# A change to a kernel

A Trainium2 kernel in raw Bass. Each change is traced through the code before it is run; then its result is given, and at the end why.

## The kernel

This version passes the check below. Parts that the changes do not touch are left out, as marked.

~~~python
import math
from contextlib import ExitStack
import numpy as np
import concourse.bass as bass
from concourse import mybir
def macaron_kernel(nc, x, W_in, b_in, conv_w, conv_b, W_xp, b_xp, W_dt, b_dt, A_log, D_skip, W_out, b_out,
                   alpha, beta, Wg, W1, W2, W3, Ws1, Ws2, Ws3, out):
    F32, BF16, U32 = mybir.dt.float32, mybir.dt.bfloat16, mybir.dt.uint32
    ALU, ACT = mybir.AluOpType, mybir.ActivationFunctionType
    BATCH, LEN, C = x.shape
    E, _, H = W1.shape
    HS = Ws1.shape[1]
    DI = W_in.shape[1] // 2
    NS = A_log.shape[1]
    TAPS = conv_w.shape[2]
    P = 128
    NSEQ = 2
    TG = NSEQ * LEN
    TILES = TG // P
    G = BATCH // NSEQ
    HALVES = DI // P
    EH = E * H
    NCHUNK = -(-(EH + HS) // P)
    ECHUNK = EH // P
    LAST = EH + HS - (NCHUNK - 1) * P
    SLOTS = NS * HALVES
    PAD = TAPS - 1
    LN_EPS, STD_EPS = 1e-5, 1e-6
    PARTS = 3
    KP = 32 * PARTS
    ORDER = list(range(ECHUNK, NCHUNK)) + list(range(ECHUNK))
    def rows(j):
        return LAST if j == NCHUNK - 1 else P
    PLAN = {
        1: ["gate_y"], 2: ["outproj"], 3: ["x1n", "outT"], 4: ["resid_ln"], 5: ["ln_scale"], 6: ["ln_out"],
        7: ["stats1"], 8: ["norm1"], 9: ["xT1"], 10: ["logits1"], 11: ["route1"], 12: ["weights1"], 13: ["wT1"],
        14: ["stats0"], 15: ["norm0"], 16: ["yT0"], 17: ["addy0", "xT0"], 18: ["stats2", "logits0"],
        19: ["norm2", "route0"], 20: ["xT2", "weights0"], 21: ["in0"], 22: ["in1"], 23: ["conv0", "in2"],
        24: ["conv1", "in3"], 25: ["wT0"], 26: ["dt0"], 27: ["dt1"], 28: ["xproj"], 29: ["bcparts", "delta"],
        30: ["bcT"], 31: ["yT1", "addy1"],
    }
    UP0, UP1 = 0, 15
    MISC_ENTRY = ["xT0", "logits0", "wT0"]
    MISC_LEAD = ["yT0", "xT2", "in0", "in1", "in2", "in3", "dt0", "dt1", "xproj", "bcT"]
    MISC_TAIL = ["outproj", "outT", "xT1", "logits1", "wT1", "yT1"]
    def enters(k):
        return not isinstance(k, int) or 0 <= k + 2 < G
    def lead(k):
        return not isinstance(k, int) or 0 <= k + 1 < G
    def scans(k):
        return not isinstance(k, int) or 0 <= k < G
    def tail(k):
        return not isinstance(k, int) or k >= 1
    def misc_list(k):
        names = (enters(k) * MISC_ENTRY) + (lead(k) * MISC_LEAD) + (tail(k) * MISC_TAIL)
        return [n for s in range(SLOTS) for n in PLAN.get(s, []) if n in names]
    def before(k, names_of):
        if isinstance(k, int):
            return sum(len(names_of(i)) for i in range(-2, k))
        return sum(len(names_of(i)) for i in range(-2, 1)) + (k - 1) * len(names_of(1))
    def turn(k, name):
        return before(k, misc_list) + misc_list(k).index(name) + 1
    def turn_last(k, name):
        after = misc_list(k - 1 if isinstance(k, int) else 0)
        return before(k, misc_list) - (len(after) - 1 - after.index(name))
    def ffn_no(k, f):
        if isinstance(k, int) and k < 1:
            return k + 1
        if isinstance(k, int) and k >= G - 1:
            return 2 * (G - 1) + (k - (G - 1))
        return 2 * k + f
    def route_no(k, step):
        return ffn_no(k, 1) if step.endswith("1") else ffn_no(k + 1, 0)
    def fcount(k, f, per, n):
        return ffn_no(k, f) * per + n
    def f_parity(k, f):
        return ffn_no(k, f) % 2 if isinstance(k, int) else f
    def up_unit(k, slot):
        if UP0 <= slot < UP0 + NCHUNK and lead(k):
            return 0, slot - UP0
        if UP1 <= slot < UP1 + NCHUNK and tail(k):
            return 1, slot - UP1
        return None
    def gate_unit(k, slot):
        return up_unit(k, slot - 1) if slot else None
    def back_unit(k, slot):
        return up_unit(k, slot - 2) if slot > 1 else None
    def iterations(engine, body):
        body(-2, 0)
        body(-1, 1)
        body(0, 0)
        with engine.Fori(1, G - 3, 2) as k:
            body(k, 1)
            body(k + 1, 0)
        for k in range(G - 3, G + 1):
            body(k, k % 2)
    ctx = ExitStack()
    with ctx:
        def sb(name, shape, dt=F32):
            return ctx.enter_context(nc.sbuf_tensor(name, shape, dt))
        def pb(name, shape=(P, TG)):
            return ctx.enter_context(nc.psum_tensor(name, list(shape), F32))
        def sem(name):
            return ctx.enter_context(nc.semaphore(name))
        XS = 4
        xres = sb("xres", [P, XS, TILES, C])
        up_w = sb("up_w", [P, 2, EH + HS])
# ... lines 108 to 121 left out
        a_neg = sb("a_neg", [P, HALVES, NS])
# ... lines 123 to 127 left out
        sel_bc = sb("sel_bc", [KP, 2 * NS, P], BF16)
        sel_w = sb("sel_w", [KP, ECHUNK, P], BF16)
# ... lines 130 to 143 left out
        xnT = [sb(f"xnT{f}", [P, TG]) for f in range(3)]
# ... lines 145 to 158 left out
        wT = [sb(f"wT{f}", [KP, TG], BF16) for f in range(2)]
        NSILU = 4
        silu = sb("silu", [P, NSILU, TG])
        mid = sb("mid", [P, 2, TG])
        gated = sb("gated", [P, NSILU, TG])
# ... lines 164 to 170 left out
        delta = [sb(f"delta{i}", [P, HALVES, TG]) for i in range(2)]
        du = [sb(f"du{i}", [P, HALVES, TG]) for i in range(2)]
        bc = sb("bc", [P, TILES, 2 * NS])
        bcrem = sb("bcrem", [P, TILES, 2 * NS])
        bcrem2 = sb("bcrem2", [P, TILES, 2 * NS])
        bcparts = sb("bcparts", [P, TILES, KP], BF16)
        bcT = [sb(f"bcT{i}", [KP, TG], BF16) for i in range(2)]
        NA, NB, NH, NC = 8, 2, 4, 4
        decay = sb("decay", [P, NA, NSEQ, LEN])
        dbx = sb("dbx", [P, NB, TG])
        hist = sb("hist", [P, NH, TG])
        crow = sb("crow", [P, NC, TG])
        prod = sb("prod", [P, 2, TG])
        yacc = [sb(f"yacc{i}", [P, HALVES, TG]) for i in range(2)]
        yg = sb("yg", [P, HALVES, TG])
        oT = sb("oT", [P, TG])
        rtok = sb("rtok", [P, TILES, C])
        ps_h1 = [pb("ps_h1a"), pb("ps_h1b")]
        ps_h2, ps_wb, ps_y, ps_b, ps_c, ps_m = (pb(n) for n in ("ps_h2", "ps_wb", "ps_y", "ps_b", "ps_c", "ps_m"))
        consts_loaded = sem("consts_loaded")
        consts_made = sem("consts_made")
        a_exped = sem("a_exped")
        a_ready = sem("a_ready")
        pads_zero = sem("pads_zero")
# ... lines 195 to 201 left out
        drop_ready = sem("drop_ready")
        edrop_ready = sem("edrop_ready")
        wparts_ready = sem("wparts_ready")
        h1_full, h2_full = sem("h1_full"), sem("h2_full")
        silu_done, mid_done, gate_done, down_done = sem("silu_done"), sem("mid_done"), sem("gate_done"), sem("down_done")
        y_taken = sem("y_taken")
        xin_ready, conv_ready, xconv_ready = sem("xin_ready"), sem("conv_ready"), sem("xconv_ready")
        zs_ready, logterm_ready, softplus_chain = sem("zs_ready"), sem("logterm_ready"), sem("softplus_chain")
        delta_ready, du_ready, bcparts_ready = sem("delta_ready"), sem("du_ready"), sem("bcparts_ready")
        decay_ready, b_full, c_full, crow_ready = sem("decay_ready"), sem("b_full"), sem("c_full"), sem("crow_ready")
        dbx_done, scan_done, prod_done, acc_done = sem("dbx_done"), sem("scan_done"), sem("prod_done"), sem("acc_done")
# ... lines 213 to 216 left out
        class Chain:
            def __init__(self, engine, sem, per, number):
                self.engine, self.sem, self.per, self.at, self.n = engine, sem, per, number * per, 0
            def link(self, ins):
                self.n += 1
                ins.then_inc(self.sem, 1)
                self.engine.wait_ge(self.sem, self.at + self.n)
            def end(self):
                assert self.n == self.per, (self.n, self.per)
        N_CONSTS, N_MADE = 22, 19
        ROUTE_LINKS, FIN_LINKS = 13, 7
        block = ctx.enter_context(nc.Block())
        @block.sync
        def _(sp):
            def load(g, slot):
                sp.dma_start(xres[:, slot, :, :],
                             x[bass.ds(g * NSEQ, NSEQ)].rearrange("b (t p) c -> p (b t) c", p=P)).then_inc(x_loaded, 16)
            def store(g, slot, k):
                sp.wait_ge(misc_taken, turn(k, "yT1"))
                sp.wait_ge(x_loaded, 16 * min(g + XS, G) if isinstance(k, int) else 16 * (g + XS))
                sp.dma_start(out[bass.ds(g * NSEQ, NSEQ)].rearrange("b (t p) c -> p (b t) c", p=P),
                             xres[:, slot, :, :]).then_inc(x_stored, 16)
                sp.wait_ge(x_stored, 16 * (g + 1))
            for g in range(XS):
                load(g, g)
                sp.wait_ge(x_loaded, 16 * (g + 1))
            with sp.Fori(1, G - XS + 1) as k:
                store(k - 1, (k - 1) % XS, k)
                load(k - 1 + XS, (k - 1) % XS)
            for k in range(G - XS + 1, G + 1):
                store(k - 1, (k - 1) % XS, k)
        @block.gpsimd
        def _(pool):
            made = 0
            def made_one(ins):
                nonlocal made
                made += 1
                ins.then_inc(consts_made, 1)
                pool.wait_ge(consts_made, made)
# ... lines 256 to 278 left out
            def power(dst, src, exponent, ready, done, value):
                pool.wait_ge(ready, value)
                nc.gpsimd.tensor_tensor(dst, src, exponent, ALU.pow).then_inc(done, 1)
            def body(k, odd):
                for slot in range(SLOTS):
                    for step in PLAN.get(slot, []):
                        if step == "stats0" and enters(k):
                            power(rstd[0][:], varp[:, 0, :], pow_mhalf[:], var_ready[0], rstd_ready[0], k + 3)
                        elif step == "stats1" and tail(k):
                            power(rstd[1][:], varp[:, 1, :], pow_mhalf[:], var_ready[1], rstd_ready[1], k)
                        elif step == "stats2" and lead(k):
                            power(rstd1[:, 1 - odd, :], varp[:, 2, :], pow_mhalf[:], var_ready[2],
                                  rstd_ready[2], k + 2)
                        elif step == "resid_ln" and tail(k):
                            power(stdr[:, 0, :], varp[:, 3, :], pow_half[:], var_ready[3], rstd_ready[3], k)
                        elif (step == "route0" and enters(k)) or (step == "route1" and tail(k)):
                            n = route_no(k, step) + 1
                            pool.wait_ge(drop_ready, n)
                            nc.gpsimd.tensor_tensor(edrop[:], euler[:], drop[:], ALU.pow).then_inc(edrop_ready, 1)
                    if scans(k):
                        s, half = divmod(slot, HALVES)
                        m = SLOTS * k + slot
                        pool.wait_ge(scan_done, m + 1)
                        pool.wait_ge(crow_ready, NS * k + s + 1)
                        if s == 0:
                            nc.gpsimd.tensor_tensor(yacc[odd][:, half, :],
                                                    hist[:, slot % NH, :], crow[:, s % NC, :], ALU.mult
                                                    ).then_inc(prod_done, 1)
                        else:
                            if slot > 3 or not isinstance(k, int) or k > 0:
                                pool.wait_ge(acc_done, (SLOTS - HALVES) * k + slot - 3)
                            nc.gpsimd.tensor_tensor(prod[:, slot % 2, :], hist[:, slot % NH, :], crow[:, s % NC, :],
                                                    ALU.mult).then_inc(prod_done, 1)
                        if slot > HALVES:
                            accumulate(k, odd, slot - 1)
                        if slot == SLOTS - 1:
                            accumulate(k, odd, slot)
            def accumulate(k, odd, slot):
                half = slot % HALVES
                pool.wait_ge(prod_done, SLOTS * k + slot + 1)
                if slot >= 2 * HALVES:
                    pool.wait_ge(acc_done, (SLOTS - HALVES) * k + slot - HALVES - 1)
                y = yacc[odd][:, half, :]
                nc.gpsimd.tensor_tensor(y, y, prod[:, slot % 2, :], ALU.add).then_inc(acc_done, 1)
            iterations(pool, body)
        @block.scalar
        def _(act):
            n_const = 0
            def const(dst, src):
                nonlocal n_const
                n_const += 1
                act.dma_start(dst, src).then_inc(consts_loaded, 16)
            with nc.allow_non_contiguous_dma(reason="small constants in column form"):
                const(a_log[:], A_log.rearrange("(h p) s -> p h s", p=P))
# ... lines 333 to 353 left out
            assert n_const == N_CONSTS, n_const
            act.wait_ge(consts_loaded, 16 * n_const)
            nc.scalar.activation(a_exp[:], a_log[:], ACT.Exp).then_inc(a_exped, 1)
            act.wait_ge(a_ready, 1)
            act.wait_ge(pads_zero, 5)
            def take(k, name):
                act.wait_ge(misc_full, turn(k, name))
            def decays(g, par, units):
                for slot in units:
                    s, half = divmod(slot, HALVES)
                    m = SLOTS * g + slot
                    if slot >= NA or not isinstance(g, int) or g > 0:
                        act.wait_ge(scan_done, m - NA + 1)
                    if slot == 0:
                        act.wait_ge(delta_ready, g + 1)
                    d = delta[par][:, half, :].rearrange("p (b t) -> p b t", b=NSEQ)
                    nc.scalar.activation(decay[:, slot % NA, :, 1:LEN], d[:, :, 1:LEN], ACT.Exp,
                                         scale=a_neg[:, half, s:s + 1]).then_inc(decay_ready, 1)
            def copy_c(g, s):
                act.wait_ge(c_full, NS * g + s + 1)
                if s >= NC or not isinstance(g, int) or g > 0:
                    act.wait_ge(prod_done, SLOTS * g + HALVES * (s - NC + 1))
                nc.scalar.activation(crow[:, s % NC, :], ps_c[:], ACT.Copy).then_inc(crow_ready, 1)
            def body(k, odd):
                nxt = 1 - odd
                for slot in range(SLOTS):
                    if slot == SLOTS - 1 and lead(k):
                        copy_c(k + 1, 0)
                    elif slot % HALVES and scans(k) and slot < SLOTS - 1:
                        copy_c(k, (slot + 1) // HALVES)
                    u = up_unit(k, slot)
                    if u is not None:
                        f, pos = u
                        r = rows(ORDER[pos])
                        n = fcount(k, f, NCHUNK, pos)
                        act.wait_ge(h1_full, n + 1)
                        if not isinstance(n, int) or n >= NSILU:
                            act.wait_ge(gate_done, n - NSILU + 1)
                        place = (pos + NCHUNK * f_parity(k, f)) % NSILU
                        nc.scalar.activation(silu[0:r, place, :], ps_h1[pos % 2][0:r, :],
                                             ACT.Silu).then_inc(silu_done, 1)
                    for step in PLAN.get(slot, []):
                        if step == "xT0" and enters(k) or step == "xT1" and tail(k) or step == "xT2" and lead(k):
                            take(k, step)
                            nc.scalar.activation(xnT[int(step[2])][:], ps_m[:], ACT.Copy).then_inc(misc_taken, 1)
                        elif step == "wT0" and enters(k) or step == "wT1" and tail(k):
                            take(k, step)
                            nc.scalar.activation(wT[int(step[2])][:], ps_m[0:KP, 0:TG // 2].bitcast(BF16),
                                                 ACT.Copy).then_inc(misc_taken, 1)
                        elif step == "bcT" and lead(k):
                            take(k, step)
                            nc.scalar.activation(bcT[nxt][:], ps_m[0:KP, 0:TG // 2].bitcast(BF16),
                                                 ACT.Copy).then_inc(misc_taken, 1)
                        elif step == "yT0" and lead(k) or step == "yT1" and tail(k):
                            f = int(step[2])
                            act.wait_ge(down_done, fcount(k, f, NCHUNK, NCHUNK))
                            nc.scalar.activation(yT[f][:], ps_y[:], ACT.Copy).then_inc(y_taken, 1)
                        elif step == "outproj" and tail(k):
                            take(k, step)
# ... lines 413 to 426 left out
                        elif step in ("conv0", "conv1") and lead(k):
                            half = int(step[4])
                            act.wait_ge(conv_ready, HALVES * (k + 1) + half + 1)
                            nc.scalar.activation(xconv[nxt][:, half, :],
                                                 conv[:, half, :, :].rearrange("p b t -> p (b t)"), ACT.Silu,
                                                 bias=conv_b_c[:, half:half + 1]).then_inc(xconv_ready, 1)
                        elif step in ("dt0", "dt1") and lead(k):
# ... lines 434 to 437 left out
                            if half == HALVES - 1:
                                act.wait_ge(misc_taken, turn(k, "dt1"))
                                chain = Chain(act, softplus_chain, 2, k + 1)
                                chain.link(nc.scalar.activation(dtmp[:], dpre[:], ACT.Abs))
# ... lines 442 to 444 left out
                    if slot == SLOTS - 1 and lead(k):
                        decays(k + 1, nxt, range(NA // 2))
                    elif slot % 4 == 0 and slot + 4 < SLOTS and scans(k):
                        decays(k, odd, range(slot + 4, slot + 8))
            iterations(act, body)
        @block.vector
        def _(dve):
            nc.vector.memset(xin[:, :, :, 0:PAD], 0.0).then_inc(pads_zero, 1)
            nc.vector.memset(decay[:, :, :, 0:1], 0.0).then_inc(pads_zero, 1)
            nc.vector.memset(wparts[:], 0.0).then_inc(pads_zero, 1)
            nc.vector.memset(bcparts[:], 0.0).then_inc(pads_zero, 1)
            dve.wait_ge(a_exped, 1)
            nc.vector.tensor_scalar(a_neg[:], a_exp[:], -1.0, None, ALU.mult).then_inc(a_ready, 1)
            nc.vector.memset(mid[:], 0.0).then_inc(pads_zero, 1)
            dve.wait_ge(consts_loaded, 16 * N_CONSTS)
            dve.wait_ge(consts_made, N_MADE)
            dve.wait_ge(pads_zero, 5)
            def plain_wait():
                dve.wait_ge(pads_zero, 5)
            def statistics(src, which, agg, signal_n, number, scale, shift):
                chain = Chain(dve, dve_stats, 2, number)
                for t in range(TILES):
                    ins = nc.vector.bn_stats(bnst[:, which, t, :], src[:, t, :])
                chain.link(ins)
                nc.vector.memset(carrier[:], 0.0)
                for t in range(TILES):
                    ins = nc.vector.bn_aggr(agg[:, t, :], bnst[:, which, t, :])
                chain.link(ins)
                chain.end()
                nc.vector.tensor_scalar(varp[:, which, :], agg[:, :, 1], scale, shift, ALU.mult, ALU.add
                                        ).then_inc(var_ready[which], 1)
            STATS = {"stats0": 0, "stats1": 1, "stats2": 2, "resid_ln": 3}
            def stats_list(k):
                there = {"stats0": enters(k), "stats1": tail(k), "stats2": lead(k), "resid_ln": tail(k)}
                return [STATS[n] for s in range(SLOTS) for n in PLAN.get(s, []) if there.get(n)]
            def stats_no(k, which):
                return before(k, stats_list) + stats_list(k).index(which)
            def normalise(dst, src, agg, inv):
                for t in range(TILES):
                    ins = nc.vector.tensor_scalar(dst[:, t, :], src[:, t, :], agg[:, t, 0:1], inv[:, t:t + 1],
                                                  ALU.subtract, ALU.mult)
                return ins
            def split(chain, whole, rem, rem2, parts, width):
                hi, md, lo = (parts[:, :, 32 * q:32 * q + width] for q in range(PARTS))
                chain.link(nc.vector.tensor_copy(hi, whole))
                chain.link(nc.vector.tensor_tensor(rem, whole, hi, ALU.subtract))
                chain.link(nc.vector.tensor_copy(md, rem))
                chain.link(nc.vector.tensor_tensor(rem2, rem, md, ALU.subtract))
                return nc.vector.tensor_copy(lo, rem2)
            route_chain = fin_chain = None
            def input_term(g, par, slot):
                s, half = divmod(slot, HALVES)
                dve.wait_ge(b_full, NS * g + s + 1)
                if slot == 0:
                    dve.wait_ge(du_ready, g + 1)
                nc.vector.tensor_tensor(dbx[:, slot % NB, :], du[par][:, half, :], ps_b[:], ALU.mult
                                        ).then_inc(dbx_done, 1)
            def body(k, odd):
                nonlocal route_chain, fin_chain
                nxt = 1 - odd
                entering, ahead, behind = (k + 2) % XS, (k + 1) % XS, (k - 1) % XS if tail(k) else 0
                for slot in range(SLOTS):
                    d = gate_unit(k, slot)
                    if d is not None:
# ... lines 509 to 513 left out
                        dve.wait_ge(silu_done, n + 1)
                        dve.wait_ge(h2_full, n + 1)
                        if j >= ECHUNK:
                            if not isinstance(n, int) or n >= NSILU:
                                dve.wait_ge(down_done, n - NSILU + 1)
                            nc.vector.tensor_tensor(gated[0:r, place, :], silu[0:r, place, :], ps_h2[0:r, :],
                                                    ALU.mult).then_inc(gate_done, 1)
                        else:
                            nc.vector.tensor_tensor(mid[:, pos % 2, :], silu[:, place, :], ps_h2[:], ALU.mult
                                                    ).then_inc(mid_done, 1)
                    if scans(k):
                        m = SLOTS * k + slot
                        dve.wait_ge(dbx_done, m + 1)
                        dve.wait_ge(decay_ready, m + 1)
                        if slot >= NH or not isinstance(k, int) or k > 0:
                            dve.wait_ge(prod_done, m - NH + 1)
                        nc.vector.tensor_tensor_scan(hist[:, slot % NH, :],
                                                     decay[:, slot % NA, :, :].rearrange("p b t -> p (b t)"),
                                                     dbx[:, slot % NB, :], 0.0, ALU.mult, ALU.add
                                                     ).then_inc(scan_done, 1)
                    if d is not None and j < ECHUNK:
                        dve.wait_ge(mid_done, fcount(k, f, ECHUNK, pos - (NCHUNK - ECHUNK) + 1))
                        if not isinstance(n, int) or n >= NSILU:
                            dve.wait_ge(down_done, n - NSILU + 1)
                        nc.vector.tensor_tensor(gated[:, place, :], mid[:, pos % 2, :], ps_wb[:], ALU.mult
                                                ).then_inc(gate_done, 1)
                    for step in PLAN.get(slot, []):
                        if step == "stats0" and enters(k):
# ... lines 542 to 606 left out
                        elif step in ("conv0", "conv1") and lead(k):
# ... lines 608 to 618 left out
                            chain.end()
                            ins.then_inc(conv_ready, 1)
                        elif step == "delta" and lead(k):
                            dve.wait_ge(logterm_ready, k + 2)
# ... lines 623 to 627 left out
                        elif step == "bcparts" and lead(k):
                            dve.wait_ge(misc_full, turn(k, "xproj"))
                            nc.vector.tensor_tensor(
                                bc[:], ps_m[:, 0:TILES * 2 * NS].rearrange("p (t n) -> p t n", t=TILES),
                                b_xp_b[:].unsqueeze(1).to_broadcast([P, TILES, 2 * NS]), ALU.add
                            ).then_inc(misc_taken, 1)
                            dve.wait_ge(misc_taken, turn(k, "xproj"))
                            chain = Chain(dve, dve_bc, 4, k + 1)
                            split(chain, bc[:], bcrem[:], bcrem2[:], bcparts, 2 * NS).then_inc(bcparts_ready, 1)
                            chain.end()
                        elif step == "gate_y" and tail(k):
                            dve.wait_ge(acc_done, (SLOTS - HALVES) * k)
                            chain = Chain(dve, dve_fin, FIN_LINKS, k - 1)
                            for half in range(HALVES):
                                ins = nc.vector.scalar_tensor_tensor(yg[:, half, :], xconv[nxt][:, half, :],
                                                                     d_c[:, half:half + 1], yacc[nxt][:, half, :],
                                                                     ALU.mult, ALU.add)
                            chain.link(ins)
                            nc.vector.tensor_tensor(yg[:], yg[:], zs[nxt][:], ALU.mult).then_inc(yg_ready, 1)
                            fin_chain = chain
                        elif step == "x1n" and tail(k):
# ... lines 649 to 652 left out
                        elif step == "resid_ln" and tail(k):
                            dve.wait_ge(misc_full, turn(k, "outT"))
                            r2 = rtok[:].rearrange("p t c -> p (t c)")
                            nc.vector.tensor_tensor(r2, r2, ps_m[:], ALU.add).then_inc(misc_taken, 1)
                            plain_wait()
                            dve.wait_ge(misc_taken, turn(k, "outT"))
# ... lines 659 to 672 left out
                        elif step == "ln_out" and tail(k):
                            nc.vector.tensor_tensor(xres[:, behind, :, :], xres[:, behind, :, :], rtok[:], ALU.add
                                                    ).then_inc(x_added, 1)
                    if slot == SLOTS - 1 and lead(k):
                        input_term(k + 1, nxt, 0)
                    elif slot < SLOTS - 1 and scans(k):
                        input_term(k, odd, slot + 1)
            iterations(dve, body)
        @block.tensor
        def _(pe):
            pe.wait_ge(consts_loaded, 16 * N_CONSTS)
            pe.wait_ge(consts_made, N_MADE)
            def claim(k, name):
                n = turn(k, name) - 1
                if not isinstance(n, int) or n > 0:
                    pe.wait_ge(misc_taken, n)
            def to_rows(src, width, idn, dst):
                for t in range(TILES):
                    ins = nc.tensor.transpose(dst[0:width, t * P:(t + 1) * P], src[:, t, :] if len(src.shape) == 3
                                              else src[:, t * P:(t + 1) * P], idn[:])
                return ins
            def rows_bc(g, par, s):
                if s or not isinstance(g, int) or g > 0:
                    pe.wait_ge(dbx_done, SLOTS * g + HALVES * s)
                    pe.wait_ge(crow_ready, NS * g + s)
                nc.tensor.matmul(ps_b[:], sel_bc[:, s, :], bcT[par][:], start=True, stop=True).then_inc(b_full, 1)
                nc.tensor.matmul(ps_c[:], sel_bc[:, NS + s, :], bcT[par][:], start=True, stop=True
                                 ).then_inc(c_full, 1)
            def body(k, odd):
                nxt = 1 - odd
                for slot in range(SLOTS):
                    if slot == SLOTS - 1 and lead(k):
                        pe.wait_ge(misc_taken, turn(k, "bcT"))
                        rows_bc(k + 1, nxt, 0)
                    elif slot % HALVES and scans(k) and slot < SLOTS - 1:
                        rows_bc(k, odd, (slot + 1) // HALVES)
                    u = up_unit(k, slot)
                    if u is not None:
                        f, pos = u
# ... lines 712 to 714 left out
                        if pos == 0:
                            pe.wait_ge(misc_taken, turn(k, "xT1") if f else turn_last(k, "xT0"))
                        if not isinstance(n, int) or n >= 2:
                            pe.wait_ge(silu_done, n - 1)
                        nc.tensor.matmul(ps_h1[pos % 2][0:r, :], up_w[:, 0, j * P:j * P + r], xnT[f][:],
                                         start=True, stop=True).then_inc(h1_full, 1)
                    d = back_unit(k, slot)
                    if d is not None:
                        fd, posd = d
                        jd = ORDER[posd]
                        rd = rows(jd)
                        pe.wait_ge(gate_done, fcount(k, fd, NCHUNK, posd + 1))
                        if posd == 0 and (not isinstance(k, int) or k >= 0):
                            pe.wait_ge(y_taken, ffn_no(k, fd))
                        nc.tensor.matmul(ps_y[:], down_w[0:rd, jd, :], gated[0:rd, (posd + NCHUNK * f_parity(k, fd)) % NSILU, :], start=(posd == 0),
                                         stop=(posd == NCHUNK - 1)).then_inc(down_done, 1)
                    if u is not None:
                        if not isinstance(n, int) or n >= 1:
                            pe.wait_ge(gate_done, n)
                        if j < ECHUNK:
                            if j == 0:
                                pe.wait_ge(misc_taken, turn(k, "wT1") if f else turn_last(k, "wT0"))
                            nc.tensor.matmul(ps_wb[:], sel_w[:, j, :], wT[f][:], start=True, stop=True)
                        nc.tensor.matmul(ps_h2[0:r, :], up_w[:, 1, j * P:j * P + r], xnT[f][:],
                                         start=True, stop=True).then_inc(h2_full, 1)
                    for step in PLAN.get(slot, []):
                        if step == "xT0" and enters(k) or step == "xT1" and tail(k) or step == "xT2" and lead(k):
                            f = int(step[2])
                            pe.wait_ge(norm_ready[f], (k + 3, k, k + 2)[f])
                            claim(k, step)
                            to_rows(xn[f], P, ident, ps_m).then_inc(misc_full, 1)
                        elif step == "logits0" and enters(k) or step == "logits1" and tail(k):
                            f = int(step[6])
                            claim(k, step)
                            for t in range(TILES):
                                ins = nc.tensor.matmul(ps_m[:, t * E:(t + 1) * E], xnT[f][:, t * P:(t + 1) * P],
                                                       wg[:], start=True, stop=True)
                            ins.then_inc(misc_full, 1)
                        elif step == "wT0" and enters(k) or step == "wT1" and tail(k):
                            pe.wait_ge(wparts_ready, route_no(k, step) + 1)
                            claim(k, step)
                            to_rows(wparts, KP, ident_bf, ps_m[:, 0:TG // 2].bitcast(BF16)).then_inc(misc_full, 1)
                        elif step == "bcT" and lead(k):
                            pe.wait_ge(bcparts_ready, k + 2)
                            claim(k, step)
                            to_rows(bcparts, KP, ident_bf, ps_m[:, 0:TG // 2].bitcast(BF16)).then_inc(misc_full, 1)
                        elif step == "yT0" and lead(k) or step == "yT1" and tail(k):
                            f = int(step[2])
                            pe.wait_ge(y_taken, ffn_no(k, f) + 1)
                            claim(k, step)
                            to_rows(yT[f], P, ident, ps_m).then_inc(misc_full, 1)
                        elif step in ("in0", "in1", "in2", "in3") and lead(k):
                            c = int(step[2])
# ... lines 768 to 770 left out
                        elif step in ("dt0", "dt1") and lead(k):
                            c = int(step[2])
                            pe.wait_ge(xconv_ready, HALVES * (k + 2))
                            claim(k, step)
                            for half in range(HALVES):
                                ins = nc.tensor.matmul(ps_m[:], w_dt[:, half, c * P:(c + 1) * P],
                                                       xconv[nxt][:, half, :], start=(half == 0),
                                                       stop=(half == HALVES - 1))
                            ins.then_inc(misc_full, 1)
                        elif step == "xproj" and lead(k):
                            claim(k, step)
# ... lines 782 to 798 left out
_INS = ["x", "W_in", "b_in", "conv_w", "conv_b", "W_xp", "b_xp", "W_dt", "b_dt", "A_log", "D_skip", "W_out", "b_out",
        "alpha", "beta"]
_FFN = ["Wg", "W1", "W2", "W3", "Ws1", "Ws2", "Ws3"]
def kernel(**inputs):
# ... lines 803 to 806 left out
    for name in [f"L0_attn_{n}" for n in _INS] + [f"L0_ffn_{n}" for n in _FFN]:
        a = np.ascontiguousarray(inputs[name])
        arrays[name] = a
        args.append(nc.dram_tensor(name, a.shape, mybir.dt.from_np(a.dtype), kind="ExternalInput").ap())
    shape = arrays["L0_attn_x"].shape
    out = nc.dram_tensor("out", shape, mybir.dt.float32, kind="ExternalOutput").ap()
# ... lines 813 to 816 left out
~~~

## The check

Each version is built for the chip and then run in the instruction-level simulator with its race detector on. The run must end, and the outputs must be finite and agree with the reference within bounds. A version can fail by a data race, a semaphore race, a deadlock, NaN or inf, wrong values, a read of memory that it has not written, or a refusal by the build. The simulator fills memory that was never written with NaN and refuses most reads of bytes that still belong to an earlier tile. The race detector takes semaphore waits and drains, with what follows from them, as order. Queue order serves between TensorE's matmuls and transposes, except in the row-tile case below; on another engine it does not order a compute instruction's write after an earlier compute instruction's read, whatever the distance. It also counts as data races, when nothing orders them, two engines on one PSUM bank and 32-partition quadrant, reads included; two matmuls from different row tiles of one tiling mode into one bank and quadrant; and two Pool instructions in which different Q7 cores both read or both write the same 16 partitions, the cores being counted from each operand's start partition. A wait on an engine's compute instruction covers its earlier compute instructions. Most reads of SBUF or PSUM bytes last written under another tensor's name are refused, padding included.

## Change 1, to the kernel above

~~~diff
--- before.py
+++ after.py
@@ -23,7 +23,8 @@
     NCHUNK = -(-(EH + HS) // P)
     ECHUNK = EH // P
     LAST = EH + HS - (NCHUNK - 1) * P
-    SLOTS = NS * HALVES
+    SLOTS = 2 * NS
+    DI_TG = HALVES * TG
     PAD = TAPS - 1
     LN_EPS, STD_EPS = 1e-5, 1e-6
     PARTS = 3
@@ -36,8 +37,8 @@
         7: ["stats1"], 8: ["norm1"], 9: ["xT1"], 10: ["logits1"], 11: ["route1"], 12: ["weights1"], 13: ["wT1"],
         14: ["stats0"], 15: ["norm0"], 16: ["yT0"], 17: ["addy0", "xT0"], 18: ["stats2", "logits0"],
         19: ["norm2", "route0"], 20: ["xT2", "weights0"], 21: ["in0"], 22: ["in1"], 23: ["conv0", "in2"],
-        24: ["conv1", "in3"], 25: ["wT0"], 26: ["dt0"], 27: ["dt1"], 28: ["xproj"], 29: ["bcparts", "delta"],
-        30: ["bcT"], 31: ["yT1", "addy1"],
+        24: ["conv1", "in3"], 25: ["dt0"], 26: ["dt1"], 27: ["xproj"], 28: ["bcparts", "wT0"],
+        29: ["delta", "bcT"], 31: ["yT1", "addy1"],
     }
     UP0, UP1 = 0, 15
     MISC_ENTRY = ["xT0", "logits0", "wT0"]
@@ -175,18 +176,19 @@
         bcrem2 = sb("bcrem2", [P, TILES, 2 * NS])
         bcparts = sb("bcparts", [P, TILES, KP], BF16)
         bcT = [sb(f"bcT{i}", [KP, TG], BF16) for i in range(2)]
-        NA, NB, NH, NC = 8, 2, 4, 4
-        decay = sb("decay", [P, NA, NSEQ, LEN])
-        dbx = sb("dbx", [P, NB, TG])
-        hist = sb("hist", [P, NH, TG])
+        NA, NC = 4, 4
+        decay = sb("decay", [P, NA, HALVES, NSEQ, LEN])
+        dbx = sb("dbx", [P, 2, HALVES, TG])
+        hist = sb("hist", [P, 2, HALVES, TG])
         crow = sb("crow", [P, NC, TG])
-        prod = sb("prod", [P, 2, TG])
+        prod = sb("prod", [P, 2, HALVES, TG])
         yacc = [sb(f"yacc{i}", [P, HALVES, TG]) for i in range(2)]
         yg = sb("yg", [P, HALVES, TG])
         oT = sb("oT", [P, TG])
         rtok = sb("rtok", [P, TILES, C])
         ps_h1 = [pb("ps_h1a"), pb("ps_h1b")]
-        ps_h2, ps_wb, ps_y, ps_b, ps_c, ps_m = (pb(n) for n in ("ps_h2", "ps_wb", "ps_y", "ps_b", "ps_c", "ps_m"))
+        ps_h2 = [pb("ps_h2a"), pb("ps_h2b")]
+        ps_wb, ps_y, ps_bc, ps_m = (pb(n) for n in ("ps_wb", "ps_y", "ps_bc", "ps_m"))
         consts_loaded = sem("consts_loaded")
         consts_made = sem("consts_made")
         a_exped = sem("a_exped")
@@ -202,7 +204,7 @@
         drop_ready = sem("drop_ready")
         edrop_ready = sem("edrop_ready")
         wparts_ready = sem("wparts_ready")
-        h1_full, h2_full = sem("h1_full"), sem("h2_full")
+        h1_full, h2_full, wb_full = sem("h1_full"), sem("h2_full"), sem("wb_full")
         silu_done, mid_done, gate_done, down_done = sem("silu_done"), sem("mid_done"), sem("gate_done"), sem("down_done")
         y_taken = sem("y_taken")
         xin_ready, conv_ready, xconv_ready = sem("xin_ready"), sem("conv_ready"), sem("xconv_ready")
@@ -295,31 +297,29 @@
                             n = route_no(k, step) + 1
                             pool.wait_ge(drop_ready, n)
                             nc.gpsimd.tensor_tensor(edrop[:], euler[:], drop[:], ALU.pow).then_inc(edrop_ready, 1)
-                    if scans(k):
-                        s, half = divmod(slot, HALVES)
-                        m = SLOTS * k + slot
-                        pool.wait_ge(scan_done, m + 1)
+                    if scans(k) and slot % 2 == 0:
+                        s = slot // 2
+                        c_all = crow[:, s % NC, :].unsqueeze(1).to_broadcast([P, HALVES, TG])
+                        pool.wait_ge(scan_done, NS * k + s + 1)
                         pool.wait_ge(crow_ready, NS * k + s + 1)
                         if s == 0:
-                            nc.gpsimd.tensor_tensor(yacc[odd][:, half, :],
-                                                    hist[:, slot % NH, :], crow[:, s % NC, :], ALU.mult
+                            nc.gpsimd.tensor_tensor(yacc[odd][:], hist[:, s % 2, :, :], c_all, ALU.mult
                                                     ).then_inc(prod_done, 1)
                         else:
-                            if slot > 3 or not isinstance(k, int) or k > 0:
-                                pool.wait_ge(acc_done, (SLOTS - HALVES) * k + slot - 3)
-                            nc.gpsimd.tensor_tensor(prod[:, slot % 2, :], hist[:, slot % NH, :], crow[:, s % NC, :],
-                                                    ALU.mult).then_inc(prod_done, 1)
-                        if slot > HALVES:
-                            accumulate(k, odd, slot - 1)
-                        if slot == SLOTS - 1:
-                            accumulate(k, odd, slot)
-            def accumulate(k, odd, slot):
-                half = slot % HALVES
-                pool.wait_ge(prod_done, SLOTS * k + slot + 1)
-                if slot >= 2 * HALVES:
-                    pool.wait_ge(acc_done, (SLOTS - HALVES) * k + slot - HALVES - 1)
-                y = yacc[odd][:, half, :]
-                nc.gpsimd.tensor_tensor(y, y, prod[:, slot % 2, :], ALU.add).then_inc(acc_done, 1)
+                            if s > 2 or not isinstance(k, int) or k > 0:
+                                pool.wait_ge(acc_done, (NS - 1) * k + s - 2 + (s == 1))
+                            nc.gpsimd.tensor_tensor(prod[:, s % 2, :, :], hist[:, s % 2, :, :], c_all, ALU.mult
+                                                    ).then_inc(prod_done, 1)
+                        if s > 1:
+                            accumulate(k, odd, s - 1)
+                        if s == NS - 1:
+                            accumulate(k, odd, s)
+            def accumulate(k, odd, s):
+                pool.wait_ge(prod_done, NS * k + s + 1)
+                if s > 1:
+                    pool.wait_ge(acc_done, (NS - 1) * k + s - 1)
+                nc.gpsimd.tensor_tensor(yacc[odd][:], yacc[odd][:], prod[:, s % 2, :, :], ALU.add
+                                        ).then_inc(acc_done, 1)
             iterations(pool, body)
         @block.scalar
         def _(act):
@@ -358,29 +358,29 @@
             act.wait_ge(pads_zero, 5)
             def take(k, name):
                 act.wait_ge(misc_full, turn(k, name))
-            def decays(g, par, units):
-                for slot in units:
-                    s, half = divmod(slot, HALVES)
-                    m = SLOTS * g + slot
-                    if slot >= NA or not isinstance(g, int) or g > 0:
-                        act.wait_ge(scan_done, m - NA + 1)
-                    if slot == 0:
+            def decays(g, par, states):
+                for s in states:
+                    if s >= NA or not isinstance(g, int) or g > 0:
+                        act.wait_ge(scan_done, NS * g + s - NA + 1)
+                    if s == 0:
                         act.wait_ge(delta_ready, g + 1)
-                    d = delta[par][:, half, :].rearrange("p (b t) -> p b t", b=NSEQ)
-                    nc.scalar.activation(decay[:, slot % NA, :, 1:LEN], d[:, :, 1:LEN], ACT.Exp,
-                                         scale=a_neg[:, half, s:s + 1]).then_inc(decay_ready, 1)
+                    for half in range(HALVES):
+                        d = delta[par][:, half, :].rearrange("p (b t) -> p b t", b=NSEQ)
+                        ins = nc.scalar.activation(decay[:, s % NA, half, :, 1:LEN], d[:, :, 1:LEN], ACT.Exp,
+                                                   scale=a_neg[:, half, s:s + 1])
+                    ins.then_inc(decay_ready, 1)
             def copy_c(g, s):
                 act.wait_ge(c_full, NS * g + s + 1)
                 if s >= NC or not isinstance(g, int) or g > 0:
-                    act.wait_ge(prod_done, SLOTS * g + HALVES * (s - NC + 1))
-                nc.scalar.activation(crow[:, s % NC, :], ps_c[:], ACT.Copy).then_inc(crow_ready, 1)
+                    act.wait_ge(prod_done, NS * g + s - NC + 1)
+                nc.scalar.activation(crow[:, s % NC, :], ps_bc[:], ACT.Copy).then_inc(crow_ready, 1)
             def body(k, odd):
                 nxt = 1 - odd
                 for slot in range(SLOTS):
-                    if slot == SLOTS - 1 and lead(k):
+                    if slot == SLOTS - 2 and lead(k):
                         copy_c(k + 1, 0)
-                    elif slot % HALVES and scans(k) and slot < SLOTS - 1:
-                        copy_c(k, (slot + 1) // HALVES)
+                    elif slot % 2 == 0 and scans(k) and slot < SLOTS - 2:
+                        copy_c(k, slot // 2 + 1)
                     u = up_unit(k, slot)
                     if u is not None:
                         f, pos = u
@@ -445,12 +445,12 @@
                     if slot == SLOTS - 1 and lead(k):
                         decays(k + 1, nxt, range(NA // 2))
                     elif slot % 4 == 0 and slot + 4 < SLOTS and scans(k):
-                        decays(k, odd, range(slot + 4, slot + 8))
+                        decays(k, odd, range(slot // 2 + 2, slot // 2 + 4))
             iterations(act, body)
         @block.vector
         def _(dve):
             nc.vector.memset(xin[:, :, :, 0:PAD], 0.0).then_inc(pads_zero, 1)
-            nc.vector.memset(decay[:, :, :, 0:1], 0.0).then_inc(pads_zero, 1)
+            nc.vector.memset(decay[:, :, :, :, 0:1], 0.0).then_inc(pads_zero, 1)
             nc.vector.memset(wparts[:], 0.0).then_inc(pads_zero, 1)
             nc.vector.memset(bcparts[:], 0.0).then_inc(pads_zero, 1)
             dve.wait_ge(a_exped, 1)
@@ -492,12 +492,12 @@
                 chain.link(nc.vector.tensor_tensor(rem2, rem, md, ALU.subtract))
                 return nc.vector.tensor_copy(lo, rem2)
             route_chain = fin_chain = None
-            def input_term(g, par, slot):
-                s, half = divmod(slot, HALVES)
+            def input_term(g, par, s):
                 dve.wait_ge(b_full, NS * g + s + 1)
-                if slot == 0:
+                if s == 0:
                     dve.wait_ge(du_ready, g + 1)
-                nc.vector.tensor_tensor(dbx[:, slot % NB, :], du[par][:, half, :], ps_b[:], ALU.mult
+                nc.vector.tensor_tensor(dbx[:, s % 2, :, :], du[par][:],
+                                        ps_bc[:].unsqueeze(1).to_broadcast([P, HALVES, TG]), ALU.mult
                                         ).then_inc(dbx_done, 1)
             def body(k, odd):
                 nonlocal route_chain, fin_chain
@@ -516,23 +516,29 @@
                         if j >= ECHUNK:
                             if not isinstance(n, int) or n >= NSILU:
                                 dve.wait_ge(down_done, n - NSILU + 1)
-                            nc.vector.tensor_tensor(gated[0:r, place, :], silu[0:r, place, :], ps_h2[0:r, :],
+                            nc.vector.tensor_tensor(gated[0:r, place, :], silu[0:r, place, :], ps_h2[pos % 2][0:r, :],
                                                     ALU.mult).then_inc(gate_done, 1)
                         else:
-                            nc.vector.tensor_tensor(mid[:, pos % 2, :], silu[:, place, :], ps_h2[:], ALU.mult
+                            nc.vector.tensor_tensor(mid[:, pos % 2, :], silu[:, place, :], ps_h2[pos % 2][:], ALU.mult
                                                     ).then_inc(mid_done, 1)
-                    if scans(k):
-                        m = SLOTS * k + slot
-                        dve.wait_ge(dbx_done, m + 1)
-                        dve.wait_ge(decay_ready, m + 1)
-                        if slot >= NH or not isinstance(k, int) or k > 0:
-                            dve.wait_ge(prod_done, m - NH + 1)
-                        nc.vector.tensor_tensor_scan(hist[:, slot % NH, :],
-                                                     decay[:, slot % NA, :, :].rearrange("p b t -> p (b t)"),
-                                                     dbx[:, slot % NB, :], 0.0, ALU.mult, ALU.add
-                                                     ).then_inc(scan_done, 1)
+                    if slot == SLOTS - 1:
+                        if lead(k):
+                            input_term(k + 1, nxt, 0)
+                    elif scans(k) and slot % 2:
+                        input_term(k, odd, slot // 2 + 1)
+                    if scans(k) and slot % 2 == 0:
+                        s = slot // 2
+                        dve.wait_ge(dbx_done, NS * k + s + 1)
+                        dve.wait_ge(decay_ready, NS * k + s + 1)
+                        if s > 1 or not isinstance(k, int) or k > 0:
+                            dve.wait_ge(prod_done, NS * k + s - 1)
+                        nc.vector.tensor_tensor_scan(hist[:, s % 2, :, :].rearrange("p h t -> p (h t)"),
+                                                     decay[:, s % NA, :, :, :].rearrange("p h b t -> p (h b t)"),
+                                                     dbx[:, s % 2, :, :].rearrange("p h t -> p (h t)"), 0.0,
+                                                     ALU.mult, ALU.add).then_inc(scan_done, 1)
                     if d is not None and j < ECHUNK:
                         dve.wait_ge(mid_done, fcount(k, f, ECHUNK, pos - (NCHUNK - ECHUNK) + 1))
+                        dve.wait_ge(wb_full, fcount(k, f, ECHUNK, pos - (NCHUNK - ECHUNK) + 1))
                         if not isinstance(n, int) or n >= NSILU:
                             dve.wait_ge(down_done, n - NSILU + 1)
                         nc.vector.tensor_tensor(gated[:, place, :], mid[:, pos % 2, :], ps_wb[:], ALU.mult
@@ -636,7 +642,7 @@
                             split(chain, bc[:], bcrem[:], bcrem2[:], bcparts, 2 * NS).then_inc(bcparts_ready, 1)
                             chain.end()
                         elif step == "gate_y" and tail(k):
-                            dve.wait_ge(acc_done, (SLOTS - HALVES) * k)
+                            dve.wait_ge(acc_done, (NS - 1) * k)
                             chain = Chain(dve, dve_fin, FIN_LINKS, k - 1)
                             for half in range(HALVES):
                                 ins = nc.vector.scalar_tensor_tensor(yg[:, half, :], xconv[nxt][:, half, :],
@@ -673,10 +679,6 @@
                         elif step == "ln_out" and tail(k):
                             nc.vector.tensor_tensor(xres[:, behind, :, :], xres[:, behind, :, :], rtok[:], ALU.add
                                                     ).then_inc(x_added, 1)
-                    if slot == SLOTS - 1 and lead(k):
-                        input_term(k + 1, nxt, 0)
-                    elif slot < SLOTS - 1 and scans(k):
-                        input_term(k, odd, slot + 1)
             iterations(dve, body)
         @block.tensor
         def _(pe):
@@ -691,21 +693,24 @@
                     ins = nc.tensor.transpose(dst[0:width, t * P:(t + 1) * P], src[:, t, :] if len(src.shape) == 3
                                               else src[:, t * P:(t + 1) * P], idn[:])
                 return ins
-            def rows_bc(g, par, s):
+            def row_c(g, par, s):
                 if s or not isinstance(g, int) or g > 0:
-                    pe.wait_ge(dbx_done, SLOTS * g + HALVES * s)
-                    pe.wait_ge(crow_ready, NS * g + s)
-                nc.tensor.matmul(ps_b[:], sel_bc[:, s, :], bcT[par][:], start=True, stop=True).then_inc(b_full, 1)
-                nc.tensor.matmul(ps_c[:], sel_bc[:, NS + s, :], bcT[par][:], start=True, stop=True
+                    pe.wait_ge(dbx_done, NS * g + s)
+                nc.tensor.matmul(ps_bc[:], sel_bc[:, NS + s, :], bcT[par][:], start=True, stop=True
                                  ).then_inc(c_full, 1)
+            def row_b(g, par, s):
+                pe.wait_ge(crow_ready, NS * g + s + 1)
+                nc.tensor.matmul(ps_bc[:], sel_bc[:, s, :], bcT[par][:], start=True, stop=True).then_inc(b_full, 1)
             def body(k, odd):
                 nxt = 1 - odd
                 for slot in range(SLOTS):
-                    if slot == SLOTS - 1 and lead(k):
+                    if slot == SLOTS - 2 and lead(k):
                         pe.wait_ge(misc_taken, turn(k, "bcT"))
-                        rows_bc(k + 1, nxt, 0)
-                    elif slot % HALVES and scans(k) and slot < SLOTS - 1:
-                        rows_bc(k, odd, (slot + 1) // HALVES)
+                        row_c(k + 1, nxt, 0)
+                    elif slot == SLOTS - 1 and lead(k):
+                        row_b(k + 1, nxt, 0)
+                    elif scans(k) and slot < SLOTS - 2:
+                        (row_b if slot % 2 else row_c)(k, odd, slot // 2 + 1)
                     u = up_unit(k, slot)
                     if u is not None:
                         f, pos = u
@@ -729,14 +734,16 @@
                         nc.tensor.matmul(ps_y[:], down_w[0:rd, jd, :], gated[0:rd, (posd + NCHUNK * f_parity(k, fd)) % NSILU, :], start=(posd == 0),
                                          stop=(posd == NCHUNK - 1)).then_inc(down_done, 1)
                     if u is not None:
-                        if not isinstance(n, int) or n >= 1:
-                            pe.wait_ge(gate_done, n)
+                        if not isinstance(n, int) or n >= 2:
+                            pe.wait_ge(gate_done, n - 1)
+                        nc.tensor.matmul(ps_h2[pos % 2][0:r, :], up_w[:, 1, j * P:j * P + r], xnT[f][:],
+                                         start=True, stop=True).then_inc(h2_full, 1)
                         if j < ECHUNK:
                             if j == 0:
                                 pe.wait_ge(misc_taken, turn(k, "wT1") if f else turn_last(k, "wT0"))
-                            nc.tensor.matmul(ps_wb[:], sel_w[:, j, :], wT[f][:], start=True, stop=True)
-                        nc.tensor.matmul(ps_h2[0:r, :], up_w[:, 1, j * P:j * P + r], xnT[f][:],
-                                         start=True, stop=True).then_inc(h2_full, 1)
+                            pe.wait_ge(gate_done, n)
+                            nc.tensor.matmul(ps_wb[:], sel_w[:, j, :], wT[f][:], start=True, stop=True
+                                             ).then_inc(wb_full, 1)
                     for step in PLAN.get(slot, []):
                         if step == "xT0" and enters(k) or step == "xT1" and tail(k) or step == "xT2" and lead(k):
                             f = int(step[2])
~~~

### Trace

1. The diff, in order.
- Constants: `SLOTS = 2 * NS`; `DI_TG` is added and not used in the printed lines.
- `PLAN`: slots 25 to 29 now hold dt0, dt1, xproj, bcparts+wT0, delta+bcT.
- Buffers: `decay` [P,4,HALVES,NSEQ,LEN]; `dbx`, `hist`, `prod` [P,2,HALVES,TG]. PSUM: `ps_h2` becomes two banks, `ps_b`/`ps_c` become one `ps_bc`. `wb_full` is new.
- Pool: one product per state and one accumulate per state after state 0, at even slots.
- ACT: `decays` per state, `copy_c` at even slots from `ps_bc`.
- DVE: `input_term` per state at odd slots, one scan per state at even slots, `ps_h2[pos % 2]`, a `wb_full` wait, and a new `gate_y` count.
- PE: `rows_bc` is split into `row_c`/`row_b`; h2 goes before wb, with waits `gate_done` n-1 and n.

2. Sizes. `PLAN` reaches slot 31, so 32 slots; NS=16 with HALVES=2 fits. PSUM tensors: 2+2+wb,y,bc,m = 8, as before. With TG=512 the SBUF rows are: `decay` 16 KiB before and after, `hist` 8 and 8, `dbx` 4 to 8, `prod` 4 to 8. Growth is 8 KiB per partition; allocation lines are left out, so the total cannot be formed.

3. Can `ps_bc`, shared by B and C, be overwritten before its readers finish? For state s: `row_c` waits `dbx_done` NS*g+s, so B of s-1 has been read. `copy_c` waits `c_full` NS*g+s+1. `row_b` waits `crow_ready` NS*g+s+1, so ACT has read C. `input_term` waits `b_full` NS*g+s+1. The four accesses form a chain, and ACT and DVE never touch the bank together. First trip g=0, s=0: no earlier user and the dbx wait is skipped; `row_b` still waits for `crow_ready` 1. Crossing bodies, `row_c(k+1,0)` waits `dbx_done` NS*(k+1), the sixteenth input of group k.

4. Do the slots of that chain meet? Slot 0: `row_c(1)`, `copy_c(1)`; slot 1: `row_b(1)`, `input_term(1)`; slot 2: scan 1. Slot 28: C of 15; slot 29: B and input 15; slot 30: scan 15 and C of (k+1,0); slot 31: B and input of (k+1,0). Every state occurs once. At k=G-1 `lead` is false, and slots 30 and 31 fall through `slot < SLOTS - 2` on PE and ACT and through `if lead(k)` on DVE, so no stray increment appears.

5. `dbx[s%2]` is rewritten by input s+1 after scan s-1 read it. DVE queue order does not serve. `b_full` for s+1 follows `row_c(s+1)`, which waited for `dbx_done` of input s; on DVE input s (slot 2s-1) follows scan s-1 (slot 2s-2), and a wait on an instruction covers the earlier ones. The read is therefore ordered through PE and ACT.

6. `hist[s%2]`: scan s waits `prod_done` NS*k+s-1, meaning products through s-2. At k=1, s=0 the value is 15, products through 14, the last even state; s=1 waits 16, product 15. Those are exactly the earlier readers.

7. Scan values: the flattened (h b t) run has 1024 elements. `memset(decay[:, :, :, :, 0:1], 0.0)` zeroes the first column of each half and sequence, and ACT writes only 1:LEN. State is thus reset at each of the four starts. The memset precedes ACT's `pads_zero` 5 wait, and the zeros survive slot reuse.

8. `decay`: slot 31 makes states 0,1; slot 0 makes 2,3; slot 4 makes 4,5; slot 24 makes 14,15; slot 28 makes none. Each state waits `scan_done` NS*g+s-3, scan s-4, for s≥4 or later groups. One increment sits on the second half's activation and covers the first; 16 per group matches `NS * k + s + 1`. ACT slot 4 needs scans 0 and 1, DVE slots 0 and 2, so no cycle.

9. Pool. Accumulates: s=2..15 run 1..14, then 15, giving 15 = NS-1. For k=0, product s=3 waits acc 1, reader of `prod[1]`; s=2 needs nothing, because state 0 wrote `yacc`. For k>0, s=1 waits (NS-1)k, which covers accumulate 15; s=2 waits the same. Accumulate s waits product s and, for s>1, accumulate s-1; for s=1, `prod_done` 2 covers the state-0 write of `yacc`. All operands start at partition 0, so cores agree. Is the state-0 write of `yacc[odd]` ordered after `gate_y` of two groups back? `scan_done` NS*k+1 comes after `gate_y` of body k-1 on DVE. `crow` reuse waits for product s-4.

10. `ps_h2`: h2 of unit n waits `gate_done` n-1, units through n-2. Does `pos % 2` follow n across FFNs? That needs NCHUNK even or a gap. yT0 at slot 16 and UP1=15 bound NCHUNK by 15. With 14 or fewer, at slot 15 the back unit has already waited for every f=0 gate, and it precedes h2. With 15, `ps_h1` at slot 15 would reuse bank 0 after only `silu_done` 14, letting the preceding version race, so 15 contradicts its pass. From f=1 to the next body, back units at or before slot 31 wait for all gates.

11. `mid[pos % 2]` was formerly protected by h2's wait on `gate_done` n. Its last reader is gate n-2; `h2_full` n+1 now follows `gate_done` n-1, which still includes gate n-2. The weaker wait is just sufficient.

12. `ps_wb`: PE waits `gate_done` n before writing, so gate n-1 has read it. h2's signal no longer covers wb, but DVE waits `wb_full` with the same ECHUNK count as `mid_done`. wb n needs gate n-1 (DVE, same slot), which needs wb n-1 from the slot before and that slot's row matmul, issued earlier on PE. No cycle.

13. `PLAN`: `misc_list` derives turns, so the order is dt0, dt1, xproj, wT0, bcT, as PE issues it. At slot 28 PE's wT0 claims after DVE's bcparts add; ACT takes wT0, then PE's bcT waits `bcparts_ready` and that take. `row_c(k+1,0)` waits bcT's turn at slot 30. dt0 at 25 waits for conv1's `xconv_ready` from slot 24. `wT[0]` is rewritten at 28, after the f=0 reads. `delta` stays before input and decay at 31. Its body and that of weights0 are partly left out.

14. Operands: the DVE multiply has one PSUM input, a stride-0 view inside one bank; Pool's broadcast is of SBUF. The Trainium skill allows VectorE one PSUM tensor input and forbids Pool PSUM. Both hold.

15. No fault is found. Riskiest is the shared `ps_bc`, closed by `pe.wait_ge(crow_ready, NS * g + s + 1)` with the `dbx_done` wait in `row_c`; second is `mid` under the weaker h2 wait. The unseen SBUF total is the remaining doubt. The forecast is a pass.

Verdict before the run: it passes the check (chance of passing: 88 in 100).

### Result

The version passed the check.

## Why change 1 passed

A near version read memory that it had not written, or went out of bounds:

~~~text
RuntimeError: Attempt to read data for sbuf tensor decay (id: 90) accessed memory that's partially uninitialized
~~~

From that version to this one:

~~~diff
--- before.py
+++ after.py
@@ -451,5 +451,5 @@
         def _(dve):
             nc.vector.memset(xin[:, :, :, 0:PAD], 0.0).then_inc(pads_zero, 1)
-            nc.vector.memset(decay[:, :, :, 0:1], 0.0).then_inc(pads_zero, 1)
+            nc.vector.memset(decay[:, :, :, :, 0:1], 0.0).then_inc(pads_zero, 1)
             nc.vector.memset(wparts[:], 0.0).then_inc(pads_zero, 1)
             nc.vector.memset(bcparts[:], 0.0).then_inc(pads_zero, 1)
~~~

The change gives `decay` a fifth dimension: `decay = sb("decay", [P, NA, HALVES, NSEQ, LEN])`. ACT fills only `decay[:, s % NA, half, :, 1:LEN]`, so the first column of every sequence comes from one line, `nc.vector.memset(decay[:, :, :, :, 0:1], 0.0)`. Its five indices clear column 0 for every slot, half and sequence. The scan reads the whole slot through `rearrange("p h b t -> p (h b t)")`; with every column written it reads no unwritten byte, and each zero restarts the state at a sequence start, so one scan can run over both halves and sequences.

The near version keeps the old four-index form, `decay[:, :, :, 0:1]`. On the new shape that slices the NSEQ dimension: sequence 0 is cleared over all of LEN and column 0 of the second sequence is left unwritten. The message names `decay` as "partially uninitialized". The reader is likely the first `tensor_tensor_scan`, which the message does not name. The deciding rule, that a read of unwritten memory is refused, is in the stated check and the message; the indexing follows from the code.

The other large risk, B and C sharing `ps_bc`, is held by `pe.wait_ge(crow_ready, NS * g + s + 1)` and the `dbx_done` wait in `row_c`.

On a chip. No chip run of this version is shown, and a pass in the simulator leaves that open.

The trace in hindsight. The forecast was right. Step 7 decided it: it quoted the five-index memset, set it against ACT's `1:LEN`, and concluded that all four sequence starts are zeroed; the near version's run bears on exactly that line. Step 15 ranked `ps_bc` and `mid` as riskiest instead; both closures hold when recounted (`row_b` after `crow_ready`; `gate_done` n-1 includes gate n-2). One label is wrong: step 5 says `dbx[s%2]` is rewritten by input s+1, but `input_term` for s+1 writes `dbx[:, (s + 1) % 2]`, the slot that scan s-1 read; the ordering argument there holds. Sizes such as TG=512, NS=16 and the 1024-element run in steps 2 and 7 rest on shapes not printed, and step 13 touches partly omitted bodies. The result settles the open SBUF total: the build found room.

To carry over. When a buffer gains a dimension, recount the indices of every partial initialisation against the new shape: a slice that once named the column may now name the sequence, leaving bytes that a later full-width read needs unwritten.
